# A change to a kernel

A Trainium2 kernel in raw Bass for eight cores. Each change is traced through the code before it is run; then its result is given, and at the end why.

## The inputs

From the reference program:

~~~python
kernel_name = 'mk_prb_d2_jaxref_r8_9e3bfd'
~~~

The reference program's inputs, by name, type and shape, before any split over the cores:

~~~text
L0_attn_x: float32 [2, 1024, 512]
L0_attn_Wq: float32 [512, 16, 32]
L0_attn_bq: float32 [16, 32]
L0_attn_Wk: float32 [512, 16, 8]
L0_attn_bk: float32 [16, 8]
L0_attn_Wv: float32 [512, 16, 8]
L0_attn_bv: float32 [16, 8]
L0_ffn_W: float32 [512, 512]
L0_ffn_b: float32 [512]
L0_ffn_A: float32 [64, 512]
L0_ffn_B: float32 [512, 64]
L0_ffn_gate_w: float32 [4, 512]
L0_ffn_gate_b: float32 [4]
L1_attn_wq: float32 [512, 512]
L1_attn_wk: float32 [512, 512]
L1_attn_wv: float32 [512, 512]
L1_attn_wo: float32 [512, 512]
L1_ffn_A: float32 [4, 16, 512]
L1_ffn_B: float32 [4, 512, 16]
L1_ffn_Wr: float32 [4, 512]
~~~

## The kernel

This version passes the check below. Parts that the changes do not touch are left out, as marked.

~~~python
from contextlib import ExitStack
import concourse.bass as bass
import concourse.mybir as mybir
import numpy as np
F32 = mybir.dt.float32
F32R = mybir.dt.float32r
BF16 = mybir.dt.bfloat16
ALU = mybir.AluOpType
ACT = mybir.ActivationFunctionType
AX = mybir.AxisListType
CORES = 8
P = 128
EMB = 512
CH = EMB // P
BATCH, SEQ = 2, 1024
SHARE = CORES // BATCH
T = SEQ // P
OWN = (0, T // 2)
NQT = len(OWN)
QS = NQT * P
HEADS = 32
HD = EMB // HEADS
HKV = HEADS // 4
REP = HEADS // HKV
NQ = HD * HKV
# ... lines 26 to 29 left out
NEXP, LORA_R = 4, 16
R1 = NEXP * LORA_R
LORA_SCALE = 16.0 / LORA_R ** 0.5
EPS = 1e-5
SM_SCALE = 1.0 / HD ** 0.5
# ... lines 35 to 45 stand in the diff
PIECES = [(h, qt, kh) for qt, kh in ((0, 0), (1, 0), (1, 1)) for h in range(HG)]
SECOND = 2 * HG
def others_before(kb):
    return kb % (T // 2) - (kb % (T // 2) > OWN[0])
def first_query(kb):
    return kb // (T // 2) * P + (0 if kb in OWN else others_before(kb) * P // (SHARE - 1) // 2 * 2)
def masked_to(kb):
    return kb // (T // 2) * P + (P if kb in OWN else min(P, ((others_before(kb) + 1) * P + 1) // (SHARE - 1) + 1))
def after(eng, sem, n):
    if n > 0:
        eng.wait_ge(sem, n)
# ... lines 57 to 64 stand in the diff
    return 16 * 2 * (1 + sum(buffer_of(n) == buffer_of(job) for n in range(job)))
def attention_plan():
    ahead = [("S", u, n) for qt in range(NQT) for u in range(NSTK) for n in range(qt * HG, (qt + 1) * HG)][:EARLY]
    queue = [("S", u, n) for u in range(GROUPS) for n in range(len(PIECES)) if ("S", u, n) not in ahead]
    for u in range(GROUPS):
        at = queue.index(("S", u, len(PIECES) - 1)) + 1
# ... lines 71 to 74 left out
    for x in range(GROUPS * T):
        u, kb = divmod(x, T)
# ... lines 77 to 96 left out
DONE_C = CH - 1
# ... lines 98 to 102 left out
S_RING, X_RING, P_RING = 3, 2, 4
TAIL = S_AT[("TURN", 0)]
def s_bank(k):
    return k % S_RING if k < TAIL else 0
EARLY_AT = (0, 5, EARLY - 5)
SECOND_EARLY = 2
def build(nc, x_d, wq0_d, w0r_d, biases_d, wff_d, lb0_d, wq_d, wk_d, wv_d, wo_d, w1m_d, lb1_d,
          cos_d, sin_d, mask_d, out_d):
    ctx = ExitStack()
    with ctx:
        def sb(name, shape, dt=F32):
# ... lines 114 to 121 stand in the diff
        lb0 = sb("lb0", [R0 + 1, EMB])
        lb1 = sb("lb1", [R1, EMB])
        biases = sb("biases", [P, 3 * NQ + NG0 + EMB])
        bias0, gate_b, raw_bq = biases[:, 0:3 * NQ], biases[:, 3 * NQ:3 * NQ + NG0], biases[:, 3 * NQ + NG0:]
        cos_t = sb("cos_t", [P, T, GF])
# ... lines 127 to 133 stand in the diff
        neg_half = sb("neg_half", [P, 1])
        lowest = sb("lowest", [P, NG0])
# ... lines 136 to 147 left out
        mx0, sm0, rc0 = sb("mx0", [P, HD]), sb("sm0", [P, HD]), sb("rc0", [P, HD])
        rmask = sb("rmask", [P, NG0 - 1])
        midm = sb("midm", [P, R0 + 1])
# ... lines 151 to 165 stand in the diff
            po_s = later.enter_context(nc.sbuf_tensor("po_s", [P, QS], F32))
            on = later.enter_context(nc.sbuf_tensor("on", [P, NQT, HEADS, HD], F32))
# ... lines 168 to 174 stand in the diff
            pass
        wq_p = [sb("wq_hi", [P, CH, EMB], F32R), sb("wq_lo", [P, CH, EMB], F32R)]
        with ExitStack() as early:
            w0_p = [early.enter_context(nc.sbuf_tensor(f"w0_{n}", [P, CH, W0], F32R)) for n in ("hi", "lo")]
            wff_p = [early.enter_context(nc.sbuf_tensor(f"wff_{n}", [P, CH, EMB], F32R)) for n in ("hi", "lo")]
# ... lines 180 to 187 stand in the diff
            on_p = [later.enter_context(nc.sbuf_tensor(f"on_{n}", [P, NQT, CH, P], F32R)) for n in ("hi", "lo")]
            midc_t = later.enter_context(nc.sbuf_tensor("midc_t", [R1, NQT, P], F32))
# ... lines 190 to 202 stand in the diff
        b_tr1, b_p1, b_p2, b_tr2, b_k, b_v, b_kt, b_own = (ps[:, n, :] for n in range(8))
        po = ps[:, 7, 0:QS]
        high_ps = ps[:, 3:7, :].bitcast(F32R)
        lg0, pmax = b_p1[:, 3 * NQ + R0:W0], b_p1[:, W0:W0 + NG0]
        sc_p = b_own[:, 0:HD * HD].rearrange("p (d e) -> p d e", d=HD)
# ... lines 208 to 210 left out
        names = """memz consts bias_in lb0_in wk_in wv_in wq_in wo_in tab_in stair_in
            wq_sum w0_r wff_r wk_r wv_r wq_r wq_ps wq_done wo_r wo_low stair_r
            stat1 agg1 var1 rstd1 nmr1 xn1_r t1_full xn1h_r t1_sub xn1l_r
# ... lines 214 to 222 stand in the diff
        wff_in = [sem(f"wff_in{c}") for c in range(CH)]
        w0_in = [sem(f"w0_in{c}") for c in range(CH)]
        x_in = [sem(f"x_in{t}") for t in range(T)]
        parts_out = [sem(f"parts_out{n}") for n in range(3)]
        first_in = [sem(f"first_in{n}") for n in range(NSTK)]
        tile1_in = [sem(f"tile1_in{n}") for n in range(NSTK)]
        second_in = [sem(f"second_in{n}") for n in range(NSTK)]
        shift_in = [sem(f"shift_in{n}") for n in range(NSTK)]
        x_t = x_d.rearrange("(t p) e -> t p e", p=P)
        rows = "(c p) e -> p c e"
        block = ctx.enter_context(nc.Block())
        @block.sync
        def _(sp):
            sp.dma_start(xs[:, 0, :], x_t[0]).then_inc(x_in[0], 16)
# ... lines 237 to 250 left out
            sp.wait_ge(S["wk_r"], 1 + CH)
            sp.dma_start(raws[0][:, :, :], wq_d.rearrange(rows, p=P)).then_inc(S["wq_in"], 16)
            sp.dma_start(xs[:, 4, :], x_t[4]).then_inc(x_in[4], 16)
            sp.dma_start(cos_t[:, :, :], cos_d.rearrange("(t p) d -> p t d", p=P)).then_inc(S["tab_in"], 16)
            sp.dma_start(sin_t[:, :, :], sin_d.rearrange("(t p) d -> p t d", p=P)).then_inc(S["tab_in"], 16)
            sp.dma_start(w1m[:, :, :], w1m_d.rearrange(rows, p=P)).then_inc(S["tab_in"], 16)
            sp.dma_start(lb1[:, :], lb1_d).then_inc(S["tab_in"], 16)
            sp.wait_ge(S["wv_r"], 1 + CH)
            sp.dma_start(stair_f[:, :], mask_d).then_inc(S["stair_in"], 16)
            for t in range(5, T):
                sp.dma_start(xs[:, t, :], x_t[t]).then_inc(x_in[t], 16)
            def write_parts(n):
                t, qk = JOBS[n]
                sp.wait_ge(S["low_r"], n + 1)
# ... lines 265 to 285 stand in the diff
                load_keys(u, 0, SEQ, first_in[u % NSTK])
# ... lines 287 to 295 stand in the diff
            for n in range(len(JOBS)):
                write_parts(n)
                if n == JOBS.index((T // 2 - 1, "k")):
                    written(n - 1, n)
                    sp.wait_ge(S["wq_r"], 1)
                    sp.wait_ge(S["wq_done"], CH)
# ... lines 302 to 307 stand in the diff
                    written(JOBS.index((OWN[1], "q")))
                    for u in range(SECOND_EARLY):
                        load_queries(u, P, QS, tile1_in[u])
            written(*range(len(JOBS) - 3, len(JOBS)))
# ... lines 312 to 315 left out
            for e in PLAN:
                if e[0] == "SHIFT":
# ... lines 318 to 321 left out
                    if e[1] == 1:
                        sp.wait_ge(S["v_full"], T)
                        sp.dma_start(wo_raw[:, :, :], wo_d.rearrange(rows, p=P)).then_inc(S["wo_in"], 16)
                elif e[0] == "X" and e[2] == T - 1 and e[1] + NSTK < GROUPS:
                    load_again(e[1] + NSTK)
            for i in range(NQT):
                sp.wait_ge(S["y_r"], i + 1)
                sp.dma_start(out_d[i * P:(i + 1) * P, :], outs[:, i, :]).then_inc(S["y_out"], 16)
            sp.wait_ge(S["y_out"], 16 * NQT)
        @block.gpsimd
        def _(pool):
# ... lines 333 to 338 stand in the diff
            g.memset(midm[:, R0:R0 + 1], 1.0).then_inc(S["consts"], 1)
            pool.wait_ge(S["memz"], 3)
            for m in (ident, identb):
                g.affine_select(out=m[:, :], in_=m[:, :], compare_op=ALU.not_equal, fill=1.0, base=0,
                                pattern=[[-1, P]], channel_multiplier=1).then_inc(S["consts"], 1)
            g.affine_select(out=below[:, :, :], in_=below[:, :, :], compare_op=ALU.is_ge, fill=1.0, base=0,
                            pattern=[[-1, NEXP], [1, NEXP]], channel_multiplier=0).then_inc(S["consts"], 1)
            pool.wait_ge(S["consts"], 6)
            def rstd_of(t, n):
                pool.wait_ge(S[f"var{n}"], t + 1)
                after(pool, S[f"xn{n}_r"], t - 1)
                slot = stat_slot(t, n)
# ... lines 351 to 371 stand in the diff
                h = HD // 2
                pool.wait_ge(S["qkv_r"], t + 1)
                after(pool, S["sc_r"], 2 * t)
                d = half * h
                g.tensor_tensor(prod_qk[:, d:d + h], q[:, d:d + h].unsqueeze(2).broadcast_to([P, h, HD, HKV]),
                                k.unsqueeze(1).broadcast_to([P, h, HD, HKV]), ALU.mult).then_inc(S["prod_r"], 1)
# ... lines 378 to 391 left out
            for t in range(T):
# ... lines 393 to 405 left out
                elif 2 <= t < T - 2:
                    rstd_of(t + 2, 1)
# ... lines 408 to 420 stand in the diff
                    pool.wait_ge(S["x_read"], n + 1)
                    diag = probs[:, n % P_RING, :, OWN.index(kb) * P:(OWN.index(kb) + 1) * P]
                    g.affine_select(out=diag, in_=diag, compare_op=ALU.is_ge, fill=0.0, base=0,
                                    pattern=[[0, HG], [1, P]], channel_multiplier=-1).then_inc(S["sel_r"], 1)
                elif e[1] == 2 and kb % 4 in (1, 2):
# ... lines 426 to 429 left out
        def _(pe):
            te = nc.tensor
            def project(bank, xt, w, done, between={}, stop=True):
                n = bank.shape[-1]
                pairs = [(c, 0, k) for c in range(CH) for k in range(2)] + [(c, 1, 0) for c in range(CH)]
                for i, (c, a, k) in enumerate(pairs):
# ... lines 436 to 439 left out
                    last = te.matmul(bank, xt[a][:, c, :], w[k][:, c, 0:n], start=(i == 0),
                                     stop=(stop and i == len(pairs) - 1))
                last.then_inc(S[done[0]], 1)
            def turn(bank, src, done):
                for c in range(CH):
                    last = te.matmul(bank[:, c * P:(c + 1) * P], src[:, c * P:(c + 1) * P], ident[:, :],
                                     start=(c == 0), stop=(c == CH - 1), is_transpose=True)
                last.then_inc(S[done], 1)
            def take_off(bank, negative, high, done):
                te.matmul(bank.rearrange("p (c n) -> p c n", c=CH), negative[:, :], high, start=False, stop=True,
                          skip_group_check=True).then_inc(S[done], 1)
# ... lines 451 to 464 left out
            def project_k(r, between={}):
                if r == 0:
                    pe.wait_ge(S["wk_r"], 1 + CH)
                pe.wait_ge(S["xn2h_r"], r + 1)
                if r == T - 1:
                    pe.wait_ge(S["x1_r"], T)
                else:
                    after(pe, S["roped_r"], JOBS.index((r - 1, "k")) + 1 if r else 0)
                project(b_own if r == T - 1 else b_k, xn2_pair(r), wk_p, ("k_full", "xn2l_r", r + 1), between)
            def project_v(r, between={}):
                if r == 0:
                    pe.wait_ge(S["wv_r"], 1 + CH)
                    pe.wait_ge(S["wq_done"], CH - 1)
                after(pe, S["v_r"], r)
                project(b_v, xn2_pair(r), wv_p, ("v_full", "xn2l_r", r + 1), between)
            def turn2(r):
                pe.wait_ge(S["xn2_r"], r + 1)
                after(pe, S["xn2l_r"], r)
                if r == 0:
                    pe.wait_ge(S["wv_r"], 1 + CH)
                if r - 1 in OWN:
                    pe.wait_ge(S["roped_r"], JOBS.index((r - 1, "q")) + 1)
                turn(b_tr2, xn2, "t2_full")
            def sub2(r):
                pe.wait_ge(S["xn2h_r"], r + 1)
                take_off(b_tr2, negr, xn2_pair(r)[0][:, :, :], "t2_sub")
            def bank_of(n):
                return b_tr2 if n == len(JOBS) - 1 else b_kt
            def turn_job(n):
                pe.wait_ge(S["roped_r"], n + 1)
                if n == len(JOBS) - 1:
                    pe.wait_ge(S["xn2l_r"], T)
                else:
# ... lines 498 to 506 stand in the diff
                def turn_mid():
                    pe.wait_ge(S["midm_r"], t + 1)
                    te.matmul(b_tr1[0:R0 + 1, 0:P], midm[:, :], ident[:, :], is_transpose=True, start=True,
                              stop=True).then_inc(S["tmid_full"], 1)
                after(pe, S["x1a_r"], t)
                if t == 0:
                    between = {2 * c: lambda c=c: pe.wait_ge(wff_low, c + 1) for c in range(CH)}
                    between[11] = turn_mid
                    pe.wait_ge(S["lb0_in"], 16)
                else:
# ... lines 517 to 524 stand in the diff
                pe.wait_ge(S["midt_r"], t + 1)
                te.matmul(b_p2, mid_t[:, :], lb0[:, :], start=False, stop=True).then_inc(S["p2_full"], 1)
                if t + 1 < T:
                    sub1(t + 1)
# ... lines 529 to 546 stand in the diff
                        pe.wait_ge(S["wq_r"], 1)
                        pe.wait_ge(S["wq_done"], CH)
                        pe.wait_ge(S["tab_in"], 16 * 4)
                    pe.wait_ge(S["xn2l_r"], r + 1)
                    project(b_tr2, xn2_p, wq_p, ("q_full", "xn2l_r", r + 1))
                    after(pe, S["low_r"], jobs[-1] + 1 if jobs else 0)
                    for c in range(CH):
                        for a in range(2):
# ... lines 555 to 561 stand in the diff
            for t in range(T):
                step(t)
            def s_free(e):
                after(pe, S["s_read"], S_AT[e] - S_RING + 1 if S_AT[e] < TAIL else S_AT[e])
                return ps[:, s_bank(S_AT[e]), :]
# ... lines 567 to 584 stand in the diff
            def scores(u, kb):
# ... lines 586 to 605 stand in the diff
                                         start=False, stop=True, skip_group_check=True)
                last.then_inc(S["x_full"], 1)
            def weighted(u, kb):
                n = X_AT[("X", u, kb)]
                if kb in OWN:
                    pe.wait_ge(S["sel_r"], u * NQT + OWN.index(kb) + 1)
                pe.wait_ge(S["x_read"], n + 1)
                if kb == 0:
# ... lines 614 to 620 stand in the diff
                pe.wait_ge(S["po_r"], u + 1)
                bank = s_free(("OUT", u))
                for i in range(NQT):
                    last = te.transpose(bank[:, i * P:(i + 1) * P], po_s[:, i * P:(i + 1) * P], ident[:, :])
                last.then_inc(S["s_full"], 1)
            def turn_done(i):
                if i == 0:
                    pe.wait_ge(S["mid1_r"], NQT)
                bank = s_free(("TURN", i))
# ... lines 630 to 632 left out
                te.matmul(bank[0:R1, DONE_C * P:(DONE_C + 1) * P], mid1[:, i, :], ident[:, :], start=False, stop=True,
                          is_transpose=True, skip_group_check=True).then_inc(S["s_full"], 1)
# ... lines 635 to 639 left out
            def project_done(i, n):
                bank = ps[:, 1 + i, :]
# ... lines 642 to 647 left out
                if n == 2 * DONE_C + 1:
                    pe.wait_ge(S["s_read"], S_AT[("TURN", i)] + 1)
# ... lines 650 to 652 left out
            def early_pieces(n):
                for _ in range(n):
                    score_piece(*next(early)[1:])
            def piece():
                early_pieces(1)
            q4, k5, k6, k7 = range(len(JOBS) - 4, len(JOBS))
            for name in ("midt_r", "qkv_r", "midm_r", "x1a_r"):
                pe.wait_ge(S[name], T)
# ... lines 661 to 675 stand in the diff
                pe.wait_ge(S[name], len(JOBS))
            pe.wait_ge(S["m_r"], NQT)
            pe.wait_ge(S["ones_r"], 2)
            early_pieces(EARLY - 13)
# ... lines 680 to 699 left out
            for i in range(NQT):
                last = te.matmul(last_c[:, i * P:(i + 1) * P], on[:, i].rearrange("p h d -> p (h d)")[:, DONE_C * P:], ident[:, :],
# ... lines 702 to 704 left out
            te.matmul(last_c.rearrange("p (i n) -> p i n", i=NQT), negr[:, :], on_p[0][:, :, DONE_C, :], start=False, stop=True,
                      skip_group_check=True).then_inc(S["tc_sub"], 1)
            for i in range(NQT):
                for k in range(2):
                    te.matmul(ps[:, 1 + i, :], on_p[0][:, i, DONE_C, :], wo_p[k][:, DONE_C, :], start=False, stop=False,
                              skip_group_check=True)
            pe.wait_ge(S["onl_r"], 1)
            for i in range(NQT):
                te.matmul(ps[:, 1 + i, :], on_p[1][:, i, DONE_C, :], wo_p[0][:, DONE_C, :], start=False, stop=True,
                          skip_group_check=True).then_inc(S["y_full"], 1)
        @block.scalar
        def _(act):
            sc = nc.scalar
# ... lines 718 to 723 left out
            def pair2(t, low):
# ... lines 725 to 732 left out
                sc.copy(flat(pair[low][:, :, :]), b_tr2).then_inc(S["xn2l_r" if low else "xn2h_r"], 1)
            def rank_columns(t):
# ... lines 735 to 737 left out
                for n, hi in enumerate(RANKS):
                    last = sc.activation(midm[:, lo:hi], b_p1[:, 3 * NQ + lo:3 * NQ + hi], ACT.Copy,
                                         scale=1.0 if n == 0 else rmask[:, n - 1:n])
                    lo = hi
                last.then_inc(S["midm_r"], 1)
            def normal(t, n):
                act.wait_ge(S[f"nmr{n}"], t + 1)
                after(act, S[f"t{n}_full"], t)
# ... lines 746 to 758 stand in the diff
                    sc.copy(flat(banks), flat(raw[:, :, :]))
                sc.copy(flat(pair[0][:, :, :]), flat(raw[:, :, :])).then_inc(S[done], 1)
            def high_of_wq(first):
                act.wait_ge(S["wq_in"], 16)
                for c in (first, first + 1):
                    after(act, S["wq_done"], c - 1 if first else 0)
                    sc.copy(high_ps[:, 2 + c % 2, :], raws[0][:, c, :]).then_inc(S["wq_ps"], 1)
            def values(t):
                act.wait_ge(S["v_full"], t + 1)
                sc.copy(vpad[:, t, :, 0:HD], b_v.rearrange("p (h d) -> p h d", d=HD)).then_inc(S["v_r"], 1)
# ... lines 769 to 773 left out
            def step(t):
                r = t - 2
                jobs = [n for n, (k, _) in enumerate(JOBS) if k == t - 3]
# ... lines 777 to 801 left out
                    exponentials0(t)
                if r - 1 in OWN:
# ... lines 804 to 811 stand in the diff
                    high_of(raws[0], wq_p, "wq_r", "wq_in", 16)
                    high_of_wq(2)
# ... lines 814 to 816 left out
                    rank_columns(t + 1)
                elif t + 1 < T:
# ... lines 819 to 825 stand in the diff
                    act.wait_ge(S["m_full"], i + 1)
                    after(act, S["mid1_r"], i)
                    sc.copy(m_s[:, :], b_kt[:, 0:R1 + NEXP]).then_inc(S["m_r"], 1)
            normal(0, 1)
            for c in range(CH):
                act.wait_ge(S["wq_sum"], c + 1)
                sc.copy(w0_p[0][:, c, :], raw0[:, c, :]).then_inc(S["w0_r"], 1)
# ... lines 833 to 843 left out
            for t in range(T):
                step(t)
                if t == 2:
                    act.wait_ge(S["stair_in"], 16)
                    sc.copy(stair[:, :], stair_f[:, :]).then_inc(S["stair_r"], 1)
            q4, k5, k6, k7 = range(len(JOBS) - 4, len(JOBS))
            normal(T - 2, 2)
            pair2(T - 2, 0)
            pair2(T - 2, 1)
# ... lines 853 to 869 stand in the diff
                n = X_AT[("X", u, kb)]
                act.wait_ge(S["x_full"], n + 1)
                after(act, S["pv_done"], n - P_RING + 1)
                q0 = first_query(kb)
                src = ps[:, S_RING + n % X_RING * 2:S_RING + n % X_RING * 2 + 2, :].rearrange("p b (j q) -> p (b j) q", j=2)[:, :, q0:QS]
                sc.activation(probs[:, n % P_RING, :, q0:QS], src, ACT.Exp, scale=SM_SCALE).then_inc(S["x_read"], 1)
            def read_out(u):
                act.wait_ge(S["pv_done"], (u + 1) * T)
                after(act, S["s_full"], S_AT[("OUT", u - 1)] + 1 if u else 0)
                sc.copy(po_s[:, :], po).then_inc(S["po_r"], 1)
            act.wait_ge(S["q_full"], NQT)
# ... lines 881 to 896 left out
        def _(dve):
            v = nc.vector
            def stats(t, n):
                slot = stat_slot(t, n)
# ... lines 901 to 964 left out
            def rope(n):
                t, qk = JOBS[n]
                dve.wait_ge(S[qk + "_full"], (t if qk == "k" else OWN.index(t)) + 1)
                bank = b_tr2 if qk == "q" else b_own if t == T - 1 else b_k
# ... lines 969 to 972 left out
                src = bank.rearrange("p (g d) -> p g d", d=GF)
                s = ropes[:, 1, :].rearrange("p (g d) -> p g d", d=GF)
                for a, b in ((0, h), (h, 0)):
                    last = v.tensor_tensor(s[:, :, a:a + h], src[:, :, b:b + h],
# ... lines 977 to 983 left out
                v.tensor_tensor(roped[n % 2], bank, ropes[:, 1, :], ALU.add).then_inc(S["roped_r"], 1)
            def gates(i, n):
                lg1 = m_s[:, R1:]
                other = lg1p.unsqueeze(1).broadcast_to([P, NEXP, NEXP])
                own = lg1.unsqueeze(2).broadcast_to([P, NEXP, NEXP])
# ... lines 989 to 1026 left out
            def step(t):
                b, r = t - 1, t - 3
                todo = list(range(11)) if r in OWN else []
                jobs = [n for n, (k, _) in enumerate(JOBS) if k == r]
# ... lines 1031 to 1110 left out
            def low_of(t, c):
                if t < 3:
                    raw, pair, done = ((raws[0], wk_p, "wk_r"), (raw_v, wv_p, "wv_r"), (raws[0], wq_p, "wq_r"))[t]
                    bank = ps[:, 3 + c, :]
                    if t == 2:
                        dve.wait_ge(S["wq_ps"], c + 1)
                        bank, done = ps[:, 5 + c % 2, :], "wq_done"
                    else:
                        dve.wait_ge(S[done], 1)
                    v.tensor_tensor(pair[1][:, c, :], raw[:, c, :], bank, ALU.subtract).then_inc(S[done], 1)
            def low0(c):
                dve.wait_ge(S["w0_r"], c + 1)
                v.tensor_tensor(w0_p[1][:, c, :], raw0[:, c, :], w0_p[0][:, c, :].bitcast(F32), ALU.subtract).then_inc(w0_low, 1)
# ... lines 1124 to 1130 stand in the diff
                    v.tensor_reduce(raw0[:, c, 0:NQ], raws[0][:, c, :].rearrange("p (f r) -> p f r", r=REP), AX.X,
                                    ALU.add).then_inc(S["wq_sum"], 1)
# ... lines 1133 to 1139 left out
            for c in range(CH):
                dve.wait_ge(S["wff_r"], c + 1)
                v.tensor_tensor(wff_p[1][:, c, :], raws[1][:, c, :], ps[:, 3 + c, :], ALU.subtract).then_inc(wff_low, 1)
            for t in range(T):
                step(t)
            def row_max(u, n):
                h, qt, kh = PIECES[n]
                k = S_AT[("S", u, n)]
                dve.wait_ge(S["s_full"], k + 1)
# ... lines 1149 to 1155 stand in the diff
                else:
# ... lines 1157 to 1174 stand in the diff
                after(dve, S["s_read"], S_AT[("OUT", u - 1)] + 1 if u else 0)
                src = ps[:, s_bank(k), 0:QS].rearrange("p (i h w) -> p i h w", i=NQT, h=HG)
                v.reciprocal(rsum[:, :, :], src[:, :, :, HD]).then_inc(S["rs_r"], 1)
                dve.wait_ge(S["rs_r"], u + 1)
                for i in range(NQT):
                    last = v.tensor_tensor(on[:, i, u * HG:(u + 1) * HG, :], src[:, i, :, 0:HD],
                                           rsum[:, i, :].unsqueeze(2).broadcast_to([P, HG, HD]), ALU.mult)
                last.then_inc(S["s_read"], 1)
            def split_done(i):
                bank = ps[:, 0, :]
                chunks = bank[:, 0:DONE_C * P].rearrange("p (c n) -> p c n", c=DONE_C)
                dve.wait_ge(S["s_full"], S_AT[("TURN", i)] + 1)
                v.tensor_copy(midc_t[:, i, :], bank[0:R1, DONE_C * P:(DONE_C + 1) * P]).then_inc(S["mct_r"], 1)
                v.tensor_copy(on_p[0][:, i, 0:DONE_C, :], chunks).then_inc(S["onh_r"], 1)
                dve.wait_ge(S["tc_sub"], i + 1)
                v.tensor_copy(on_p[1][:, i, 0:DONE_C, :], chunks).then_inc(S["s_read"], 1)
# ... lines 1191 to 1194 left out
            k5, k6, k7 = range(len(JOBS) - 3, len(JOBS))
# ... lines 1196 to 1228 left out
def token_order(j):
    own = np.arange(j, SEQ, SHARE)
# ... lines 1231 to 1238 left out
def kernel(**inputs):
# ... lines 1240 to 1257 left out
    for c in range(CORES):
# ... lines 1259 to 1261 left out
        own = {"x": a["L0_attn_x"][c // SHARE][order], **shared, "cos": cos, "sin": sin, "stair": stair}
# ... lines 1263 to 1269 left out
    own = [o.reshape(T, P)[list(OWN)].reshape(-1) for o in orders]
# ... lines 1271 to 1274 left out
~~~

## The check

Each version is built for the chip and then run in the instruction-level simulator with its race detector on. The run must end, and the outputs must be finite and agree with the reference within bounds. A version can fail by a data race, a semaphore race, a deadlock, NaN or inf, wrong values, a read of memory that it has not written, or a refusal by the build. The simulator fills memory that was never written with NaN and refuses most reads of bytes that still belong to an earlier tile. The race detector takes semaphore waits and drains, with what follows from them, as order. Queue order serves between TensorE's matmuls and transposes, except in the row-tile case below; on another engine it does not order a compute instruction's write after an earlier compute instruction's read, whatever the distance. It also counts as data races, when nothing orders them, two engines on one PSUM bank and 32-partition quadrant, reads included; two matmuls from different row tiles of one tiling mode into one bank and quadrant; and two Pool instructions in which different Q7 cores both read or both write the same 16 partitions, the cores being counted from each operand's start partition. A wait on an engine's compute instruction covers its earlier compute instructions. Most reads of SBUF or PSUM bytes last written under another tensor's name are refused, padding included.

## Change 1, to the kernel above

~~~diff
--- before.py
+++ after.py
@@ -35,11 +35,13 @@
 HG = 4
 GROUPS = HEADS // HG
 GF = HG * HD
-NPARTS = 3
+NPARTS = 2
 NT = NPARTS * (NPARTS + 1) // 2
 KR = NT * HD
+ROWS = P // 2
+PAIRS = HG // 2
+LOADS = 4
 MASKED = -1e30
-ONES = float(np.uint32(0x3F803F80).view(np.float32))
 OW = 32
 NSTK = 4
 HALF = SEQ // 2
@@ -57,8 +59,6 @@
 def stat_slot(t, n):
     return 2 * (n - 1) + t % 2
 JOBS = [(t, qk) for t in range(T) for qk in ("k", "q") if qk == "k" or t in OWN]
-def place(job, k):
-    return k if JOBS[job][1] == "q" else NPARTS - 1 - k
 def buffer_of(job):
     return 2 if job == len(JOBS) - 1 else job % 2
 def parts_written(job):
@@ -114,8 +114,8 @@
             return ctx.enter_context(nc.sbuf_tensor(name, shape, dt))
         def sem(name):
             return ctx.enter_context(nc.semaphore(name))
-        kparts_d = nc.dram_tensor("kparts", [2, CH, NPARTS, GF, SEQ], BF16, kind="Internal").ap()
-        qparts_d = nc.dram_tensor("qparts", [2, CH, NPARTS, GF, QS], BF16, kind="Internal").ap()
+        kparts_d = nc.dram_tensor("kparts", [2, CH, NPARTS, GF, SEQ], F32, kind="Internal").ap()
+        qparts_d = nc.dram_tensor("qparts", [2, CH, NPARTS, GF, QS], F32, kind="Internal").ap()
         xs = sb("xs", [P, T, EMB])
         vpad = sb("vpad", [P, T, HEADS, OW])
         w1m = sb("w1m", [P, CH, R1 + NEXP])
@@ -127,7 +127,6 @@
         sin_t = sb("sin_t", [P, T, GF])
         ident = sb("ident", [P, P])
         identb = sb("identb", [P, P], BF16)
-        negb = sb("negb", [P, P], BF16)
         negr = sb("negr", [P, P], F32R)
         stair = sb("stair", [P, HALF], BF16)
         below = sb("below", [P, NEXP, NEXP])
@@ -151,15 +150,16 @@
         mid_t = sb("mid_t", [R0 + 1, P])
         ropes = sb("ropes", [P, 2, EMB])
         roped = [ropes[:, 0, :], raw_bq]
-        part = [sb(f"part{n}", [P, CH, NPARTS, P], BF16) for n in range(2)]
+        part = [sb(f"part{n}", [P, CH, NPARTS, P], F32R) for n in range(2)]
+        ones_t = sb("ones_t", [2, ROWS])
         m_s = sb("m_s", [P, R1 + NEXP])
         mid1 = sb("mid1", [P, NQT, R1])
         ngm, gsum, grec = sb("ngm", [P, 1]), sb("gsum", [P, 1]), sb("grec", [P, 1])
         eg1 = sb("eg1", [P, NEXP])
         eqm, cnt = (sb(n, [P, NEXP, NEXP]) for n in ("eqm", "cnt"))
-        pmx = sb("pmx", [P, NSTK, HG, 3])
-        nshift = sb("nshift", [P, 2, HG, NQT], BF16)
-        shift_t = [sb(f"shift_t{n}", [2 * HG * NQT, P], BF16) for n in range(NSTK)]
+        pmx = sb("pmx", [P, NSTK, 2, PAIRS, 3])
+        nshift = sb("nshift", [P, 2, 2, PAIRS, NQT], BF16)
+        shift_t = [sb(f"shift_t{n}", [2 * HG * NQT, P]) for n in range(2)]
         rsum = sb("rsum", [P, NQT, HG])
         with ExitStack() as later:
             masked = later.enter_context(nc.sbuf_tensor("masked", [P, 2, HALF], BF16))
@@ -168,7 +168,7 @@
         prod_qk = sb("prod_qk", [P, HD, HD, HKV])
         with nc.sbuf_tensor("raws1", [P, CH, EMB], F32) as raws1:
             pass
-        with nc.sbuf_tensor("part2", [P, CH, NPARTS, P], BF16) as part2:
+        with nc.sbuf_tensor("part2", [P, CH, NPARTS, P], F32R) as part2:
             part.append(part2)
         prod_av = sb("prod_av", [P, HD, HKV, HD])
         with nc.sbuf_tensor("probs", [P, P_RING, HG, QS], F32) as probs:
@@ -180,8 +180,8 @@
             wk_p = [early.enter_context(nc.sbuf_tensor(f"wk_{n}", [P, CH, EMB], F32R)) for n in ("hi", "lo")]
             wv_p = [early.enter_context(nc.sbuf_tensor(f"wv_{n}", [P, CH, EMB], F32R)) for n in ("hi", "lo")]
         with ExitStack() as later:
-            late_stk = [(later.enter_context(nc.sbuf_tensor(f"q_stk{n}", [P, HG, QS], BF16)),
-                         later.enter_context(nc.sbuf_tensor(f"k_stk{n}", [P, HG, SEQ], BF16))) for n in range(1, NSTK)]
+            late_stk = [(later.enter_context(nc.sbuf_tensor(f"q_stk{n}", [P, PAIRS, QS], F32)),
+                         later.enter_context(nc.sbuf_tensor(f"k_stk{n}", [P, PAIRS, SEQ], F32))) for n in range(1, NSTK)]
             later.enter_context(nc.sbuf_tensor("unused", [P, 2 * CH * (W0 + EMB) - (NSTK - 1) * HG * (QS + SEQ) // 2], F32))
             wo_raw = later.enter_context(nc.sbuf_tensor("wo_raw", [P, CH, EMB], F32))
             wo_p = [later.enter_context(nc.sbuf_tensor(f"wo_{n}", [P, CH, EMB], F32R)) for n in ("hi", "lo")]
@@ -190,13 +190,14 @@
             outs = later.enter_context(nc.sbuf_tensor("outs", [P, NQT, EMB], F32))
         ctx.enter_context(nc.sbuf_tensor("early_weights", [P, 2 * CH * (W0 + 3 * EMB)], F32))
         with ExitStack() as later:
-            q_stk0 = later.enter_context(nc.sbuf_tensor("q_stk0", [P, HG, QS], BF16))
-            k_stk0 = later.enter_context(nc.sbuf_tensor("k_stk0", [P, HG, SEQ], BF16))
+            q_stk0 = later.enter_context(nc.sbuf_tensor("q_stk0", [P, PAIRS, QS], F32))
+            k_stk0 = later.enter_context(nc.sbuf_tensor("k_stk0", [P, PAIRS, SEQ], F32))
         raws = [sb("raws0", [P, CH, EMB]), raws1]
         with nc.sbuf_tensor("raw_v", [P, CH, EMB], F32) as raw_v:
             pass
+        with nc.sbuf_tensor("stair_f", [P, HALF], F32) as stair_f:
+            pass
         raw0 = sb("raw0", [P, CH, W0])
-        stair_f = sb("stair_f", [P, HALF])
         q_stk = [q_stk0] + [q for q, _ in late_stk]
         k_stk = [k_stk0] + [k for _, k in late_stk]
         ps = ctx.enter_context(nc.psum_tensor("ps", [P, 8, 512], F32))
@@ -214,9 +215,9 @@
             p1_full qkv_r lg0_r pmax_r mask_r midm_r tmid_full midt_r ff_done p2_full
             prod_r pav_last sc_r mx_r sub_r pe_r sm_r rc_r pav_r att_r attn_r x1a_r x1_r
             stat2 agg2 var2 rstd2 nmr2 xn2_r t2_full xn2h_r t2_sub xn2l_r
-            k_full v_full q_full v_r turned_r rope_r roped_r kt_full hi_r hi_sub mid_r mid_sub low_r m_full m_r
+            k_full v_full q_full v_r turned_r rope_r roped_r kt_full hi_r hi_sub low_r m_full m_r
             ngm_r lgp_r eg_r gt_r eq_r eqm_r cnt_r rank_r ge_r gsum_r grec_r gate_r mid1_r
-            ones_r pads_r s_full s_read pm_r nh_r nl_r x_full x_read sel_r pv_done po_r rs_r
+            ones_r one_r s_full s_read pm_r nh_r nl_r x_full x_read sel_r pv_done po_r rs_r
             tc_full onh_r tc_sub onl_r mct_r y_full y_r y_out""".split()
         S = {n: sem(n) for n in names}
         w0_low, wff_low = sem("w0_low"), sem("wff_low")
@@ -265,21 +266,27 @@
                 to, i = (qparts_d, OWN.index(t)) if qk == "q" else (kparts_d, t)
                 for half in range(2):
                     sp.dma_start(to[half, :, :, :, i * P:(i + 1) * P].rearrange("c m r s -> r (c m) s"),
-                                 part[buffer_of(n)][half * GF:(half + 1) * GF].rearrange("r c m s -> r (c m) s")).then_inc(parts_out[buffer_of(n)], 16)
-            def of_group(parts, u):
-                return parts[u % 2, u // 2].rearrange("m (d h) s -> (m d) h s", h=HG)
+                                 part[buffer_of(n)][half * GF:(half + 1) * GF].bitcast(F32).rearrange("r c m s -> r (c m) s")).then_inc(parts_out[buffer_of(n)], 16)
+            def of_group(parts, u, half):
+                return parts[u % 2, u // 2].rearrange("m (d g j) s -> j (m d) g s", g=PAIRS, j=2)[half]
             def load_queries(u, q0, q1, done):
-                at = 0
-                for n in range(NPARTS, 0, -1):
-                    sp.dma_start(q_stk[u % NSTK][at:at + n * HD, :, q0:q1],
-                                 of_group(qparts_d, u)[0:n * HD, :, q0:q1]).then_inc(done, 16)
-                    at += n * HD
+                for half in range(2):
+                    src, at = of_group(qparts_d, u, half)[:, :, q0:q1], half * ROWS
+                    sp.dma_start(q_stk[u % NSTK][at:at + 2 * HD, :, q0:q1], src).then_inc(done, 16)
+                    sp.dma_start(q_stk[u % NSTK][at + 2 * HD:at + KR, :, q0:q1], src[0:HD]).then_inc(done, 16)
             def load_keys(u, k0, k1, done):
-                at = 0
-                for n in range(NPARTS, 0, -1):
-                    sp.dma_start(k_stk[u % NSTK][at:at + n * HD, :, k0:k1],
-                                 of_group(kparts_d, u)[(NPARTS - n) * HD:, :, k0:k1]).then_inc(done, 16)
-                    at += n * HD
+                for half in range(2):
+                    src, at = of_group(kparts_d, u, half)[:, :, k0:k1], half * ROWS
+                    sp.dma_start(k_stk[u % NSTK][at:at + HD, :, k0:k1], src[0:HD]).then_inc(done, 16)
+                    sp.dma_start(k_stk[u % NSTK][at + HD:at + KR, :, k0:k1], src).then_inc(done, 16)
+            def ones_rows(n):
+                if n == 0:
+                    sp.wait_ge(S["one_r"], 1)
+                    sp.wait_ge(S["stair_r"], 1)
+                for half in range(2):
+                    at = half * ROWS + KR
+                    sp.dma_start(k_stk[n][at:at + 2, :, :].rearrange("p g (x s) -> p (g x) s", s=ROWS),
+                                 ones_t[:, :].unsqueeze(1).broadcast_to([2, PAIRS * SEQ // ROWS, ROWS])).then_inc(first_in[n], 16)
             def load_again(u):
                 sp.wait_ge(S["x_full"], X_AT[("X", u - NSTK, T - 1)] + 1)
                 load_queries(u, 0, QS, first_in[u % NSTK])
@@ -287,9 +294,11 @@
             def shift_rows(u):
                 slot = u % NSTK
                 sp.wait_ge(S["s_read"], S_AT[("SHIFT", u)] + 1)
-                for n in range(2):
-                    sp.dma_start(q_stk[slot][KR + n:KR + n + 1, :, :].rearrange("p h s -> p (h s)"),
-                                 shift_t[slot][n * HG * NQT:(n + 1) * HG * NQT, :]).then_inc(shift_in[slot], 16)
+                for half in range(2):
+                    for n in range(2):
+                        at, row = half * ROWS + KR + n, (half * 2 + n) * PAIRS * NQT
+                        sp.dma_start(q_stk[slot][at:at + 1, :, :].rearrange("p g s -> p (g s)"),
+                                     shift_t[u % 2][row:row + PAIRS * NQT, :]).then_inc(shift_in[slot], 16)
             def written(*jobs):
                 for n in jobs:
                     sp.wait_ge(parts_out[buffer_of(n)], parts_written(n))
@@ -302,6 +311,7 @@
                     for u in range(NSTK):
                         if u == 1:
                             sp.wait_ge(S["p2_full"], T)
+                        ones_rows(u)
                         load_queries(u, 0, P, first_in[u])
                         load_keys(u, 0, HALF, first_in[u])
                 elif n == JOBS.index((OWN[1], "q")) + 1:
@@ -333,6 +343,7 @@
             g = nc.gpsimd
             g.memset(ident[:, :], 0.0).then_inc(S["memz"], 1)
             g.memset(identb[:, :], 0.0).then_inc(S["memz"], 1)
+            g.memset(ones_t[:, :], 1.0).then_inc(S["one_r"], 1)
             g.memset(below[:, :, :], 0.0).then_inc(S["memz"], 1)
             g.memset(neg_half[:, :], -0.5).then_inc(S["consts"], 1)
             g.memset(lowest[:, :], -3.0e38).then_inc(S["consts"], 1)
@@ -351,21 +362,6 @@
                 g.tensor_tensor(rstd[:, slot], vare[:, slot], neg_half[:, :], ALU.pow).then_inc(S[f"rstd{n}"], 1)
                 pool.wait_ge(S[f"rstd{n}"], t + 1)
                 g.tensor_scalar(nmr[:, slot], agg[:, slot, 0:1], rstd[:, slot], -1.0, ALU.mult, ALU.mult).then_inc(S[f"nmr{n}"], 1)
-            def ones_row(n):
-                if n == 0:
-                    pool.wait_ge(S["wq_r"], 1)
-                    pool.wait_ge(S["wq_done"], CH)
-                    pool.wait_ge(S["stair_r"], 1)
-                else:
-                    pool.wait_ge(S["p2_full"], T)
-                pool.wait_ge(S["prod_r"], 2 * (6 if n == 0 else T))
-                pool.wait_ge(S["pav_r"], 2 * 5 if n == 0 else 2 * T - 1)
-                pool.wait_ge(S["nmr2"], 4 if n == 0 else T)
-                pool.wait_ge(S["nmr1"], T)
-                after(pool, S["pads_r"], n)
-                rows = k_stk[n][KR:KR + 2, :, :].rearrange("p h s -> p (h s)").bitcast(F32)
-                g.memset(rows, ONES).then_inc(S["pads_r"], 1)
-                pool.wait_ge(S["pads_r"], n + 1)
             def products_qk(t, half):
                 q = qkv[:, t % 3, 0:NQ].rearrange("p (d g) -> p d g", g=HKV)
                 k = qkv[:, t % 3, NQ:2 * NQ].rearrange("p (d g) -> p d g", g=HKV)
@@ -408,13 +404,9 @@
                 if t >= 2:
                     products_av(t - 1, 0)
                     products_av(t - 1, 1)
-                if t == 5:
-                    ones_row(0)
             products_av(T - 1, 0)
             rstd_of(T - 2, 2)
             rstd_of(T - 1, 2)
-            for n in range(1, NSTK):
-                ones_row(n)
             for n, e in enumerate(e for e in PLAN if e[0] == "X"):
                 kb = e[2]
                 if kb in OWN:
@@ -498,9 +490,9 @@
                     after(pe, S["low_r"], n)
                 after(pe, S["m_r"], sum(r + 2 < JOBS[n][0] + 3 for r in OWN))
                 turn(bank_of(n), roped[n % 2], "kt_full")
-            def sub_job(n, k):
-                pe.wait_ge(S[("hi_r", "mid_r")[k]], n + 1)
-                take_off(bank_of(n), negb, part[buffer_of(n)][:, :, place(n, k), :], ("hi_sub", "mid_sub")[k])
+            def sub_job(n):
+                pe.wait_ge(S["hi_r"], n + 1)
+                take_off(bank_of(n), negr, part[buffer_of(n)][:, :, 0, :], "hi_sub")
             def step(t):
                 r = t - 2
                 jobs = [n for n, (k, _) in enumerate(JOBS) if k == t - 3]
@@ -517,8 +509,6 @@
                     between = {4: turn_mid}
                 if t == T - 1:
                     between[8] = lambda: turn_job(jobs[0])
-                if t - 4 in OWN:
-                    between[2] = lambda: sub_job(JOBS.index((t - 4, "q")), 1)
                 project(b_p2, xn1_p, wff_p, ("ff_done", "xn1l_r", t + 1), between, stop=False)
                 if t + 1 < T:
                     turn1(t + 1)
@@ -529,18 +519,16 @@
                     between = {7: lambda: turn2(r), 11: lambda: sub2(r)} if r >= 0 else {}
                     if jobs:
                         between[1] = lambda: turn_job(jobs[0])
-                        between[5] = lambda: sub_job(jobs[0], 0)
-                        between[9] = lambda: sub_job(jobs[0], 1)
+                        between[5] = lambda: sub_job(jobs[0])
                     project1(t + 1, between)
                 else:
                     turn2(r)
-                    sub_job(jobs[0], 0)
+                    sub_job(jobs[0])
                     sub2(r)
-                    sub_job(jobs[0], 1)
                 if r >= 0:
                     project_k(r)
                     project_v(r, {8: lambda: turn2(T - 2)} if t == T - 1 else
-                              {6: lambda: turn_job(jobs[1]), 10: lambda: sub_job(jobs[1], 0)} if jobs[1:] else {})
+                              {6: lambda: turn_job(jobs[1]), 10: lambda: sub_job(jobs[1])} if jobs[1:] else {})
                 if r in OWN:
                     i = OWN.index(r)
                     if i == 0:
@@ -555,7 +543,7 @@
                             last = te.matmul(b_kt[:, 0:R1 + NEXP], xn2_p[a][:, c, :].bitcast(F32), w1m[:, c, :],
                                              start=(c == 0 and a == 0), stop=(c == CH - 1 and a == 1))
                     last.then_inc(S["m_full"], 1)
-            pe.wait_ge(S["consts"], 8)
+            pe.wait_ge(S["consts"], 7)
             turn1(0)
             sub1(0)
             project1(0, {2 * c: lambda c=c: pe.wait_ge(w0_low, c + 1) for c in range(CH)})
@@ -567,18 +555,20 @@
             def score_piece(u, n):
                 h, qt, kh = PIECES[n]
                 if n == 0:
-                    pe.wait_ge(first_in[u % NSTK], (u // NSTK + 1) * 16 * 2 * NPARTS)
+                    pe.wait_ge(first_in[u % NSTK], 16 * (2 + (u // NSTK + 1) * 2 * LOADS))
                 elif u < NSTK and n == HG:
-                    pe.wait_ge(tile1_in[u], 16 * NPARTS)
+                    pe.wait_ge(tile1_in[u], 16 * LOADS)
                 elif u < NSTK and n == SECOND:
-                    pe.wait_ge(second_in[u], 16 * NPARTS)
+                    pe.wait_ge(second_in[u], 16 * LOADS)
                 bank = s_free(("S", u, n))
-                te.matmul(bank, q_stk[u % NSTK][0:KR, h, qt * P:(qt + 1) * P],
-                          k_stk[u % NSTK][0:KR, h, kh * HALF:(kh + 1) * HALF], start=True, stop=True).then_inc(S["s_full"], 1)
+                g, at = h // 2, h % 2 * ROWS
+                te.matmul(bank, q_stk[u % NSTK][at:at + KR, g, qt * P:(qt + 1) * P].bitcast(F32R),
+                          k_stk[u % NSTK][at:at + KR, g, kh * HALF:(kh + 1) * HALF].bitcast(F32R), start=True, stop=True,
+                          tile_position=(at, 0)).then_inc(S["s_full"], 1)
             def shifts(u):
                 pe.wait_ge(S["nl_r"], u + 1)
                 bank = s_free(("SHIFT", u))
-                te.transpose(bank.bitcast(BF16)[0:2 * HG * NQT, 0:P], nshift[:, :, :, :].rearrange("p n h k -> p (n h k)"),
+                te.transpose(bank.bitcast(BF16)[0:2 * HG * NQT, 0:P], nshift[:, :, :, :, :].rearrange("p j n g k -> p (j n g k)"),
                              identb[:, :]).then_inc(S["s_full"], 1)
             def x_view(n):
                 return ps[:, S_RING + n % X_RING * 2:S_RING + n % X_RING * 2 + 2, :]
@@ -586,20 +576,20 @@
                 n = X_AT[("X", u, kb)]
                 slot = u % NSTK
                 if kb == 0:
-                    pe.wait_ge(shift_in[slot], (u // NSTK + 1) * 32)
-                    if u < NSTK:
-                        pe.wait_ge(S["pads_r"], u + 1)
+                    pe.wait_ge(shift_in[slot], (u // NSTK + 1) * 64)
                 after(pe, S["x_read"], n - X_RING + 1)
                 q0, q1 = first_query(kb), masked_to(kb)
                 view = x_view(n)
                 stairs = kb not in OWN
                 k0 = (kb % (T // 2)) * P
-                for b in range(2):
-                    for j in range(2):
-                        last = te.matmul(view[:, b, j * 256 + q0:(j + 1) * 256], k_stk[slot][0:KR + 2, 2 * b + j, kb * P:(kb + 1) * P],
-                                         q_stk[slot][0:KR + 2, 2 * b + j, q0:QS], start=(j == 0), stop=(j == 1 and not stairs),
-                                         skip_group_check=True)
-                    if stairs:
+                for g in range(PAIRS):
+                    for b in range(2):
+                        rows = slice(b * ROWS, b * ROWS + KR + 2)
+                        last = te.matmul(view[:, b, g * QS + q0:(g + 1) * QS], k_stk[slot][rows, g, kb * P:(kb + 1) * P].bitcast(F32R),
+                                         q_stk[slot][rows, g, q0:QS].bitcast(F32R), start=(g == 0), stop=(g == 1 and not stairs),
+                                         skip_group_check=True, tile_position=(b * ROWS, 0))
+                if stairs:
+                    for b in range(2):
                         at = kb // (T // 2) * P
                         last = te.matmul(view[:, b].rearrange("p (j q) -> p j q", j=2)[:, :, q0:q1], stair[:, k0:k0 + P],
                                          identb[:, q0 - at:q1 - at].unsqueeze(1).broadcast_to([P, 2, q1 - q0]),
@@ -614,7 +604,7 @@
                     after(pe, S["po_r"], u)
                 q0 = first_query(kb)
                 for j in range(HG):
-                    last = te.matmul(po[j * OW:(j + 1) * OW, q0:QS], vpad[:, kb, u * HG + j, :], probs[:, n % P_RING, j, q0:QS],
+                    last = te.matmul(po[j * OW:(j + 1) * OW, q0:QS], vpad[:, kb, u * HG + j, :], probs[:, n % P_RING, j % 2 * PAIRS + j // 2, q0:QS],
                                      start=(kb == 0), stop=(kb == T - 1), tile_position=(0, j * OW))
                 last.then_inc(S["pv_done"], 1)
             def turn_out(u):
@@ -661,15 +651,13 @@
             pe.wait_ge(S["stair_r"], 1)
             early_pieces(2)
             turn_job(q4)
-            project_k(T - 2, {1: lambda: sub2(T - 2), 7: lambda: sub_job(q4, 0), 9: piece, 11: lambda: sub_job(q4, 1)})
-            project_v(T - 2, {3: lambda: turn2(T - 1), 5: lambda: turn_job(k5), 9: lambda: sub_job(k5, 0)})
-            project_k(T - 1, {1: lambda: sub2(T - 1), 3: lambda: sub_job(k5, 1), 5: piece, 6: lambda: turn_job(k6), 8: piece,
-                              9: lambda: sub_job(k6, 0), 11: piece})
+            project_k(T - 2, {1: lambda: sub2(T - 2), 7: lambda: sub_job(q4), 9: piece})
+            project_v(T - 2, {3: lambda: turn2(T - 1), 5: lambda: turn_job(k5), 9: lambda: sub_job(k5)})
+            project_k(T - 1, {1: lambda: sub2(T - 1), 5: piece, 6: lambda: turn_job(k6), 8: piece,
+                              9: lambda: sub_job(k6), 11: piece})
             piece()
-            project_v(T - 1, {1: lambda: sub_job(k6, 1), 4: piece, 8: lambda: turn_job(k7), 9: piece, 11: lambda: sub_job(k7, 0)})
-            early_pieces(2)
-            sub_job(k7, 1)
-            early_pieces(2)
+            project_v(T - 1, {4: piece, 8: lambda: turn_job(k7), 9: piece, 11: lambda: sub_job(k7)})
+            early_pieces(4)
             for name in ("xn2l_r", "v_r"):
                 pe.wait_ge(S[name], T)
             for name in ("roped_r", "low_r"):
@@ -746,13 +734,13 @@
                 sc.activation((xn1 if n == 1 else xn2)[:, :], xs[:, t, :], ACT.Identity, bias=nmr[:, stat_slot(t, n)],
                               scale=rstd[:, stat_slot(t, n)]).then_inc(S[f"xn{n}_r"], 1)
             def job(n, k):
-                act.wait_ge(S[("kt_full", "hi_sub", "mid_sub")[k]], n + 1)
+                act.wait_ge(S[("kt_full", "hi_sub")[k]], n + 1)
                 if k == 0 and buffer_of(n) == 2:
                     act.wait_ge(S["att_r"], 2 * T)
                 elif k == 0 and n >= 2:
                     act.wait_ge(parts_out[buffer_of(n)], parts_written(n - 2))
                 bank = b_tr2 if n == len(JOBS) - 1 else b_kt
-                sc.copy(part[buffer_of(n)][:, :, place(n, k), :], bank.rearrange("p (c n) -> p c n", c=CH)).then_inc(S[("hi_r", "mid_r", "low_r")[k]], 1)
+                sc.copy(part[buffer_of(n)][:, :, k, :], bank.rearrange("p (c n) -> p c n", c=CH)).then_inc(S[("hi_r", "low_r")[k]], 1)
             def high_of(raw, pair, done, wait, n, banks=None):
                 act.wait_ge(S[wait], n)
                 if banks is not None:
@@ -804,8 +792,6 @@
                     i = OWN.index(r - 1)
                     act.wait_ge(S["ngm_r"], i + 1)
                     sc.activation(eg1[:, :], m_s[:, R1:], ACT.Exp, bias=ngm[:, :]).then_inc(S["eg_r"], 1)
-                if jobs:
-                    job(jobs[0], 2)
                 if r >= 0:
                     pair2(r, 1)
                 if t == 2:
@@ -819,7 +805,7 @@
                     exponentials0(t)
                     rank_columns(t + 1)
                 for n in jobs[1:] if t < T - 1 else ():
-                    for k in range(3):
+                    for k in range(NPARTS):
                         job(n, k)
                 if r in OWN:
                     i = OWN.index(r)
@@ -853,17 +839,15 @@
             job(q4, 0)
             values(T - 3)
             job(q4, 1)
-            job(q4, 2)
             normal(T - 1, 2)
             job(k5, 0)
             pair2(T - 1, 0)
             job(k5, 1)
             pair2(T - 1, 1)
-            job(k5, 2)
             values(T - 2)
-            for k in range(3):
+            for k in range(NPARTS):
                 job(k6, k)
-            for k in range(3):
+            for k in range(NPARTS):
                 job(k7, k)
             values(T - 1)
             def exponentials(u, kb):
@@ -1124,7 +1108,6 @@
             stats(0, 1)
             dve.wait_ge(S["consts"], 6)
             v.tensor_scalar(negr[:, :], ident[:, :], -1.0, None, ALU.mult).then_inc(S["consts"], 1)
-            v.tensor_scalar(negb[:, :], ident[:, :], -1.0, None, ALU.mult).then_inc(S["consts"], 1)
             for c in range(CH + 1):
                 if c < CH:
                     dve.wait_ge(w0_in[c], 32)
@@ -1149,7 +1132,7 @@
                 if n == 0:
                     after(dve, S["nl_r"], u - NSTK + 1)
                 src = ps[:, s_bank(k), :]
-                col = pmx[:, u % NSTK, h, qt + kh:qt + kh + 1]
+                col = pmx[:, u % NSTK, h % 2, h // 2, qt + kh:qt + kh + 1]
                 if qt == kh:
                     after(dve, S["s_read"], k - 1)
                     v.tensor_tensor_reduce(masked[:, k % 2, :], src, stair[:, :], 1.0, -3.0e38, ALU.add, ALU.max, col).then_inc(S["s_read"], 1)
@@ -1157,18 +1140,20 @@
                     v.tensor_reduce(col, src, AX.X, ALU.max).then_inc(S["s_read"], 1)
             def shift(u):
                 dve.wait_ge(S["s_read"], S_AT[("S", u, len(PIECES) - 1)] + 1)
-                v.tensor_tensor(pmx[:, u % NSTK, :, 1:2], pmx[:, u % NSTK, :, 1:2], pmx[:, u % NSTK, :, 2:3], ALU.max).then_inc(S["pm_r"], 1)
+                v.tensor_tensor(pmx[:, u % NSTK, :, :, 1:2], pmx[:, u % NSTK, :, :, 1:2], pmx[:, u % NSTK, :, :, 2:3], ALU.max).then_inc(S["pm_r"], 1)
                 dve.wait_ge(S["pm_r"], u + 1)
                 after(dve, S["s_full"], S_AT[("SHIFT", u - 1)] + 1 if u else 0)
-                v.tensor_scalar(nshift[:, 0], pmx[:, u % NSTK, :, 0:NQT], -1.0, None, ALU.mult).then_inc(S["nh_r"], 1)
+                own = pmx[:, u % NSTK, :, :, 0:NQT]
+                v.tensor_scalar(nshift[:, :, 0], own, -1.0, None, ALU.mult).then_inc(S["nh_r"], 1)
                 dve.wait_ge(S["nh_r"], u + 1)
-                v.scalar_tensor_tensor(out=nshift[:, 1], in0=pmx[:, u % NSTK, :, 0:NQT], scalar=-1.0, in1=nshift[:, 0],
+                v.scalar_tensor_tensor(out=nshift[:, :, 1], in0=own, scalar=-1.0, in1=nshift[:, :, 0],
                                        op0=ALU.mult, op1=ALU.subtract).then_inc(S["nl_r"], 1)
             def shift_copy(u):
                 k = S_AT[("SHIFT", u)]
                 dve.wait_ge(S["s_full"], k + 1)
-                after(dve, shift_in[u % NSTK], u // NSTK * 32)
-                v.tensor_copy(shift_t[u % NSTK][:, :], ps[:, s_bank(k), :].bitcast(BF16)[0:2 * HG * NQT, 0:P]).then_inc(S["s_read"], 1)
+                if u >= 2:
+                    dve.wait_ge(shift_in[(u - 2) % NSTK], ((u - 2) // NSTK + 1) * 64)
+                v.tensor_copy(shift_t[u % 2][:, :].bitcast(F32R), ps[:, s_bank(k), :].bitcast(BF16)[0:2 * HG * NQT, 0:P]).then_inc(S["s_read"], 1)
             def divide(u):
                 k = S_AT[("OUT", u)]
                 dve.wait_ge(S["s_full"], k + 1)
~~~

### Trace

**Step 1. Hunks in order.**
- Constants: NPARTS 3→2, so NT=3 and KR=48. ROWS=64, PAIRS=2, LOADS=4. `ONES` and `place` go.
- DRAM parts BF16→F32. `negb` goes. `part` becomes F32R, `ones_t` is new, `pmx`/`nshift` are reshaped, `shift_t` is two F32 slots.
- `part2` becomes F32R; `late_stk`, `q_stk0`, `k_stk0` become F32 with two pairs. `stair_f` moves into the `raw_v` place.
- Semaphores `mid_r`, `mid_sub`, `pads_r` go; `one_r` is new.
- SP: parts written as F32, four loads per call, `ones_rows`, four shift DMAs.
- Pool: `ones_t` memset; `ones_row` goes.
- PE: one subtraction per job, `consts` 7, row tiles at 0 and 64, new tail order, new `probs` index.
- ACT: two copies per job. DVE: no `negb`, new `pmx` index, new shift layout and slot wait.

**Step 2. Space.** Each stack was 4·1280·2 = 10240 bytes and is now 2·1280·4 = 10240, so the late region keeps its size. `part` grows 3072→4096, twice, for +2048. `shift_t` stays at 1024 in all; `negb` −256 and `ones_t` +256 cancel. `stair_f` (2048) no longer sits after `raw0`. The region from `raw_v` was 16·W0+2048 and becomes max(8192, 16·W0). `unused` needs 8(W0+512) at or above 7680, so W0≥448, and at least 1024 comes back. Net growth is at most about 1 KiB; the total cannot be formed from the printed lines.

**Step 3. `stair_f` over `raw_v`, `raw0` and the end of `k_stk0`.** `q_stk0`+`k_stk0` is 10240 bytes starting at `raws0` (8192), so the last 2048 bytes of `k_stk0` are exactly `stair_f`. Does the stair DMA hit live raw data? SP has `sp.wait_ge(S["wv_r"], 1 + CH)` before it: one ACT copy and four DVE subtractions of `raw_v`, which also cover earlier work on those queues, including the `raw0` reads. Does `k_stk0` get written before ACT reads `stair_f`? `ones_rows(0)` waits `stair_r` 1, and `load_keys` follows on SP. `wq_r` and `wq_done` CH cover `raws0`. Both directions are ordered.

**Step 4. Late stacks.** Slots 1..3 lie over w0 and wff. For u=1, `p2_full` T is waited before `ones_rows(1)`; PE has then finished both weights.

**Step 5. Ones.** The destination is [2, 2·1024/64=32, 64] and the source is `ones_t` broadcast to [2,32,64]. Rows are 48..49 and 112..113, all columns. `one_r` orders the memset. Reloads write only rows 0..47 and 64..111, so the ones survive under the same name.

**Step 6. Semaphore counts.** `first_in`: ones 2, queries 4, keys 4, so 160; the wait is 16·(2+1·8)=160. For u=4 another 8 give 288; the wait is 16·(2+2·8)=288. `tile1_in` and `second_in` need 64, four DMAs each. The reload increments start only after `x_full` of group u−4, which PE reached after passing its 160 wait, so no wait is met by foreign increments.

**Step 7. Operand layout.** `of_group` splits column d·4+2g+j, so h=2g+j. `score_piece` uses g=h//2, at=h%2·64. q rows are hi, lo, hi; k rows are hi, hi, lo. The products are hi·hi, lo·hi, hi·lo. `part` index 0 is hi for both kinds, so losing `place` is consistent. Merging (m d) works: the m stride 64·S equals 16 times the d stride 4·S. All SP DMAs have F32 on both sides, because `part` is bitcast, so none casts.

**Step 8. Row tiles and banks.** The suspicion is two row tiles in one PSUM bank. In `scores`, bank b takes only rows b·64, for g=0 and g=1. `start` is at g=0 in each bank, and g=1 uses other columns with clear bits and overwrites. The stair matmul spans 128 rows, so it is not a row tile of the same mode. In `score_piece`, k and k−3 share a bank with opposite tiles (h=0 and h=3), but `s_free` waits for `s_read` of k−3, and that DVE read waited for its `s_full`. For k=0,1,2 the banks differ. X banks 3..6 are reused at n+2 behind `x_read`. No unordered pair appears.

**Step 9. Legality.** K is 48 or 50, inside a 64-row tile; `q0` is rounded to even. `nshift[:, :, 0]` and `own` have three free dims of 2, two of which merge in each. `shift_t` is written as F32R from a BF16 PSUM read. The stacks are F32 bytes from DMA read as F32R; their values were already rounded by ACT into F32R `part`, or are 1.0, or are bf16-sized shifts. The Trainium skill does not say whether a builder asks more of such producers. `take_off` with `negr` and F32R `part` has matching dtypes.

**Step 10. Shift path.** Transposed rows are j·8+n·4+g·2+k. SP takes 4 rows from (half·2+n)·4 into one row of 2·256, matching g then tile. Four DMAs give 64 and `scores` waits (u//4+1)·64. `shift_t` slot u%2: at u=2 DVE waits `shift_in[0]` 64, at u=7 `shift_in[1]` 128. Those DMAs need SHIFT(u−2), earlier in PLAN, and SP's waits before them, so no cycle shows. The head order in `view` is b·2+g, and `weighted` reads `j % 2 * PAIRS + j // 2`: heads 0,1,2,3 to 0,2,1,3. This agrees.

**Step 11. Jobs and deadlock.** Step t=3: PE does turn and sub of job 0, then `project_v` turns job 1 at 6 (needing `low_r` 1) and subtracts at 10; ACT runs hi and low of job 1 afterwards. At t=4 `turn_job(2)` needs `low_r` 2, reachable. The ACT calls `job(jobs[0], 0)` and `(…, 1)` are in left-out lines. Tail: q4 sub at 7, k5 turn 5/sub 9, k6 turn 6/sub 9, k7 turn 8/sub 11; ACT's order q4, k5, `pair2(T-1,1)` (after `sub2` at 1), k6, k7 meets each. Pieces: 2+1+3+1+2+4=13, matching `EARLY - 13`, and through the k7 turn their positions are unchanged, so DVE sees no new cycle.

**Step 12. Constants and removed waits.** `consts` reaches 6 on Pool plus `negr`, 7; PE waits 7. `memz` still gets 3. The removed Pool waits protected its own memset; Pool's later selects wait `x_read`. PE's `pads_r` wait is replaced by `first_in`, which contains the ones.

**Step 13. Weighing.** No fault follows from the printed lines. The riskiest new access is the stair DMA and `k_stk0` sharing 2048 bytes, closed by `sp.wait_ge(S["stair_r"], 1)`. Remaining doubt is a build refusal over space or F32R operands. The forecast is that the version passes.

Verdict before the run: it passes the check (chance of passing: 75 in 100).

### Result

The version passed the check. It also gave the right result on a Trainium2 chip.

## Why change 1 passed

A near version failed with a semaphore race:

~~~text
SemaphoreRace: PE (I-1393) waits for semaphore $192 pads_r >= 32, which can be met by SP (I-107) (incremented it to 16), SP (I-108) (incremented it to 32) and also by SP (I-138) (incremented it to 112), SP (I-139) (incremented it to 128): on hardware the wait may pass after either.
~~~

From that version to this one:

~~~diff
--- before.py
+++ after.py
@@ -218,5 +218,5 @@
             k_full v_full q_full v_r turned_r rope_r roped_r kt_full hi_r hi_sub low_r m_full m_r
             ngm_r lgp_r eg_r gt_r eq_r eqm_r cnt_r rank_r ge_r gsum_r grec_r gate_r mid1_r
-            ones_r one_r pads_r s_full s_read pm_r nh_r nl_r x_full x_read sel_r pv_done po_r rs_r
+            ones_r one_r s_full s_read pm_r nh_r nl_r x_full x_read sel_r pv_done po_r rs_r
             tc_full onh_r tc_sub onl_r mct_r y_full y_r y_out""".split()
         S = {n: sem(n) for n in names}
@@ -287,5 +287,5 @@
                     at = half * ROWS + KR
                     sp.dma_start(k_stk[n][at:at + 2, :, :].rearrange("p g (x s) -> p (g x) s", s=ROWS),
-                                 ones_t[:, :].unsqueeze(1).broadcast_to([2, PAIRS * SEQ // ROWS, ROWS])).then_inc(S["pads_r"], 16)
+                                 ones_t[:, :].unsqueeze(1).broadcast_to([2, PAIRS * SEQ // ROWS, ROWS])).then_inc(first_in[n], 16)
             def load_again(u):
                 sp.wait_ge(S["x_full"], X_AT[("X", u - NSTK, T - 1)] + 1)
@@ -556,5 +556,5 @@
                 h, qt, kh = PIECES[n]
                 if n == 0:
-                    pe.wait_ge(first_in[u % NSTK], (u // NSTK + 1) * 16 * 2 * LOADS)
+                    pe.wait_ge(first_in[u % NSTK], 16 * (2 + (u // NSTK + 1) * 2 * LOADS))
                 elif u < NSTK and n == HG:
                     pe.wait_ge(tile1_in[u], 16 * LOADS)
@@ -578,6 +578,4 @@
                 if kb == 0:
                     pe.wait_ge(shift_in[slot], (u // NSTK + 1) * 64)
-                    if u < NSTK:
-                        pe.wait_ge(S["pads_r"], 32 * (u + 1))
                 after(pe, S["x_read"], n - X_RING + 1)
                 q0, q1 = first_query(kb), masked_to(kb)
~~~

The easiest place to break was the completion count of the ones rows. They are now written by SP DMAs instead of Pool memsets. All four slots' copies can be issued before PE's first check, since SP does not wait for that check before it issues them.

The near version counted them on one semaphore, `pads_r`. Two DMAs of 16 for each of four slots give 128. PE's wait for 32 was meant for slot 0 (I-107, I-108), but the message says I-138 and I-139, which took the count to 112 and 128, can also meet it. Those values make them slot 3's pair.

Here `first_in[n]` takes the increments. PE waits for `16 * (2 + (u // NSTK + 1) * 2 * LOADS)`. For u=0..3 that is 160, the whole total of two ones DMAs, four query loads and four key loads. For u=4..7 it is 288. A reload adds to the slot only after `sp.wait_ge(S["x_full"], ...)` of group u-4, so after PE's 160 wait. No other increment can meet either wait.

The rule comes from the message. The Trainium skill's DMA page gives the chip side: DMAs in flight on a shared semaphore can fill each other's count, so each in-flight slot needs its own.

The trace in hindsight. The forecast was right. Step 6 decided it: it counted the ones DMAs into the 160 and 288 of each slot's `first_in`, which is what the near version lacked, and showed that reload increments come after the 160 wait, an order that the near version also had. Step 12 tied the lost `pads_r` wait to `first_in`. The build settles the open doubts of steps 2 and 9: the space fits and the F32R bitcasts of DMA-filled stacks are accepted. Step 11 rests partly on left-out ACT lines for `job(jobs[0], 0)` and `job(jobs[0], 1)`, and step 10 on the unprinted PLAN order; the passing run supports both. The chip result was right as well.

To carry over. When an engine's memset becomes DMAs for several slots, check that the reader's wait counts every increment on its semaphore that is ordered neither after that wait nor after the increments it counts; counting each slot's completions on a semaphore of that slot, as here, is one way.
